# A change to a kernel

A Trainium2 kernel in raw Bass. Each change is traced through the code before it is run; then its result is given, and at the end why.

## The inputs

From the reference program:

~~~python
kernel_name = 'mk_adaln_d2_jaxref_r8_7abfa1'
~~~

The reference program's inputs, by name, type and shape:

~~~text
L0_attn_x: float32 [1, 1024, 256]
L0_attn_Wq: float32 [256, 256]
L0_attn_bq: float32 [256]
L0_attn_Wk: float32 [256, 256]
L0_attn_bk: float32 [256]
L0_attn_Wv: float32 [256, 256]
L0_attn_bv: float32 [256]
L0_attn_Wg: float32 [256, 256]
L0_attn_bg: float32 [256]
L0_attn_Wo: float32 [256, 256]
L0_attn_bo: float32 [256]
L0_ffn_gate_W_packed: int32 [2048, 128]
L0_ffn_gate_scales: float32 [2048, 8]
L0_ffn_up_W_packed: int32 [2048, 128]
L0_ffn_up_scales: float32 [2048, 8]
L0_ffn_down_W_packed: int32 [256, 1024]
L0_ffn_down_scales: float32 [256, 64]
L0_c: float32 [1, 256]
L0_wmod: float32 [256, 1536]
L1_attn_Wq: float32 [256, 256]
L1_attn_bq: float32 [256]
L1_attn_Wk: float32 [256, 256]
L1_attn_bk: float32 [256]
L1_attn_Wv: float32 [256, 256]
L1_attn_bv: float32 [256]
L1_attn_Wo: float32 [256, 256]
L1_attn_bo: float32 [256]
L1_ffn_ln1_w: float32 [256]
L1_ffn_ln2_w: float32 [256]
L1_ffn_Wq: float32 [256, 256]
L1_ffn_Wk: float32 [256, 256]
L1_ffn_Wv: float32 [256, 256]
L1_ffn_Wo: float32 [256, 256]
L1_ffn_A: float32 [256, 16]
L1_ffn_B: float32 [16, 1024]
L1_ffn_W_in_base: float32 [1024, 256]
L1_ffn_W_up_base: float32 [1024, 256]
L1_ffn_W_down: float32 [256, 1024]
L1_c: float32 [1, 256]
L1_wmod: float32 [256, 1536]
~~~

## The kernel

This version passes the check below. Parts that the changes do not touch are left out, as marked.

~~~python
from contextlib import ExitStack
import numpy as np
import concourse.bass as bass
from concourse import mybir
ALU = mybir.AluOpType
ACT = mybir.ActivationFunctionType
AX = mybir.AxisListType.X
F32 = mybir.dt.float32
F32R = mybir.dt.float32r
BF16 = mybir.dt.bfloat16
I32 = mybir.dt.int32
U16 = mybir.dt.uint16
P = 128
T = 1024
D = 256
H = 16
DH = D // H
NT = T // P
KC = D // P
HALF = 512
NH = T // HALF
CHUNK = 64
F0, F1 = 2048, 1024
FC = (F0 // P, F1 // P)
FC_BASE = (0, F0 // P)
R = 16
VW = P + 8
PARTS_ROWS = 96
NEG = -1.0e30
P1 = [(qt, ch) for qt in range(NT) for ch in range(qt // 4 + 1)]
P2 = [(c, kt) for c in range(NH) for kt in range(4 * c + 4)]
GROUPS = H // 4
P1_AHEAD = 56
SPARE = GROUPS * len(P2) - 12
ROWMAX_LAG = 6
def p1_width(qt, ch):
    return min(HALF, (qt + 1) * P - ch * HALF)
def p2_cols(c, kt):
    q0 = max(kt * P, c * HALF)
    return q0, (c + 1) * HALF - q0
def is_diag(c, kt):
    return kt // 4 == c
WT_BANK = (6, 7, 6, 7, 6, 6, 7, 0, 1, 6, 7, 0)
KV_BANK = (2, 3, 6)
RING = 3
# ... lines 46 to 49 left out
    def in_ring(what, i):
        nonlocal used
        b = used % RING
        order.append((what, i, b, holder[b]))
        holder[b] = (what, i)
        used += 1
    def chunks(n):
        nonlocal done
        for _ in range(n):
            if done < total:
                in_ring("max", done)
                done += 1
                if done % len(P1) == ROWMAX_LAG and done > len(P1):
                    in_ring("rowmax", done // len(P1) - 1)
                if done == total:
                    in_ring("rowmax", H - 1)
# ... lines 66 to 93 left out
ORDER = attention_order()
def build(nc, a, out):
    ctx = ExitStack()
    with ctx:
        def sb(name, shape, dt=F32):
            return ctx.enter_context(nc.sbuf_tensor(name, shape, dt))
        def sem(name):
            return ctx.enter_context(nc.semaphore(name))
        def overlay(*groups):
            made, most, size = [], 0, {F32: 4, F32R: 4, I32: 4, BF16: 2, U16: 2}
            for group in groups:
                with ExitStack() as e:
                    made.append([e.enter_context(nc.sbuf_tensor(*x)) for x in group])
                most = max(most, sum(int(np.prod(x[1][1:])) * size[x[2]] for x in group))
            sb("hold_" + groups[0][0][0], [P, most // 4], F32)
            return made
# ... lines 110 to 129 left out
        ((packed, wf_hi, wf_lo, wd, nib, sgn, dbl, r16, gl, it, it_hi, it_lo), (_, v1, g, qT, cum, km), (nat,),
         (qr, kr)) = overlay(
            [("packed", [P, 3 * F0], I32), ("wf_hi", [P, 2, 6 * P], F32R), ("wf_lo", [P, 2, 6 * P], F32R),
             ("wd", [P, 2, 6 * P], F32), ("nib", [P, 2, 3 * P], U16), ("sgn", [P, 2, 3 * P], U16),
             ("dbl", [P, 2, 3 * P], BF16), ("r16", [P, 3 * P], U16), ("gl", [P, 2, HALF], F32),
             ("it", [P, 2, HALF], F32), ("it_hi", [P, 2, HALF], F32R), ("it_lo", [P, 2, HALF], F32R)],
            [("packed_", [P, 3 * F0], I32), ("v1", [P, NT, 2, VW], F32), ("g", [P, NT, D], F32),
             ("qT", [P, KC, T], F32), ("cum", [P, 4, 2, VW], F32), ("km", [P, 2, 2, VW], F32)],
            [("nat", [P, 3 * F0], F32)],
            [("qr", [P, H, T], BF16), ("kr", [P, H, T], BF16)])
        (qk,), (pt,), (parts3,) = overlay([("qk", [P, NT, 2 * D], F32)], [("pt", [P, 4, 2, HALF], F32)],
                                          [("parts3", [P, 2, 3, T], BF16)])
        part_sets = [[parts[:, 0], parts[:, 1], other[:, 0], other[:, 1]] for other in (parts2, parts3)]
        t1 = sb("t1", [P, 2, HALF])
        t2 = sb("t2", [P, 2, HALF])
        osb = t1
        (bqk0, bv0, bg0), (rb,) = overlay(
            [("bqk0", [P, 2 * D], F32), ("bv0", [P, D], F32), ("bg0", [P, D], F32)],
            [("rb", [P, T], F32)])
        bqk1 = sb("bqk1", [P, 2 * D])
        rope_c = sb("rope_c", [P, 2, NT, DH])
        rope_s = sb("rope_s", [P, 2, NT, DH])
        scales = sb("scales", [P, 3, FC[0], 8])
        vec = sb("vec", [P, 7, KC])
        vrow = sb("vrow", [7 * KC, P])
        silc = sb("silc", [P, 2, KC])
        mod = sb("mod", [P, 2, 12])
        onep = sb("onep", [P, 2, 12])
        gate = sb("gate", [P, 2, 12])
        gtmp = sb("gtmp", [P, 3, 2, 12])
        gbo = sb("gbo", [P, 2, KC])
        stats = sb("stats", [P, NT, 6])
        mv = sb("mv", [P, NT, 2])
        ve = sb("ve", [P, NT])
        sd = sb("sd", [P, NT])
        rs = sb("rs", [P, NT])
        ss = sb("ss", [P, NT])
        ident = sb("ident", [P, P])
        identb = sb("identb", [P, P], BF16)
        ones = sb("ones", [P, P])
        bd = sb("bd", [P, VW])
        minus1 = sb("minus1", [P, 1])
        tri = sb("tri", [P, P], BF16)
        rc = sb("rc", [P, 2, 2, 8])
        mx = sb("mx", [P, 2, NT, 2])
        m8 = sb("m8", [P, 2, NT])
        mr = sb("mr", [P, NT])
        m3 = sb("m3", [P, 2, 3, NT], BF16)
        m3T = sb("m3T", [P, 2, P], BF16)
        rd = sb("rd", [P, 4, 4])
        a_nat = sb("a_nat", [P, KC, R])
        a_rep = sb("a_rep", [P, KC, 96])
        a_hi = sb("a_hi", [P, KC, 96], F32R)
        a_lo = sb("a_lo", [P, KC, 96], F32R)
        woa = sb("woa", [P, KC, 96])
        b_raw = sb("b_raw", [P, F1])
        psum = ctx.enter_context(nc.psum_tensor("psum", [P, 8, HALF], F32))
        bank = [psum[:, i, :] for i in range(8)]
        scr = nc.dram_tensor("parts_scratch", [4, P, 3, T], BF16, kind="Internal").ap()
        names = """ld_x ld_vec ld_wmod0 ld_wmod0b ld_raw0 ld_bias ld_rope ld_packed ld_scales ld_wmod1
            ld_raw1 ld_raw2 ld_a ld_b
            idz ident_ok const_ok vp_ones kr_ones a_rep_ok b_zero
            silu_c mod_mm mod_cp mod_1 mod_2 mod_ok vec_t vec_ok s4 nib_ok
            wt_t wt_hi wt_lo
# ... lines 194 to 196 left out
            att_t at_e wo_m ysem bt x_upd
            qt sp_h sp_r sp_m sp_l pw qr_ld0 qr_ld1 qr_ld2 qr_ld3 vp_e
            p1_s p1_mx m_max m_step m_t m_c m_ld0 m_ld1 s2 ex pv ob ot at_r
            u_t ss_ok ss_ve ss_sd ss_rs dg rb_m rb_ok a_f a_hi_s woa_m woa_ok ab
            z_m z_ok ha_m mm_f mm_h mm_ok bst h_f h_hi_s h_ok fs
            dq w_sc wf_t wf_h wf_l g_m u_m gl_s it_s it_h it_l fdn out_done""".split()
        names += [f"nat{i}" for i in range(FC[1])]
        S = {n: sem(n) for n in names}
        block = ctx.enter_context(nc.Block())
        @block.sync
        def _(sp):
            def load(dst, src, s):
                sp.dma_start(dst, src).then_inc(S[s], 16)
# ... lines 210 to 225 left out
            load(bqk1[:, D:2 * D], a["L1_attn_bk"].partition_broadcast(P), "ld_bias")
            load(rope_c[:, :, :, :], a["rope_cos"].rearrange("l (t p) d -> p l t d", p=P), "ld_rope")
            load(rope_s[:, :, :, :], a["rope_sin"].rearrange("l (t p) d -> p l t d", p=P), "ld_rope")
            load(wmod0[:, :, 512:1536], wm0[:, :, 512:1536], "ld_wmod0b")
            load(packed[:, 0:F0].rearrange("p (f k) -> p f k", k=P),
# ... lines 231 to 233 left out
            load(packed[:, 2 * F0:3 * F0].rearrange("p (o k) -> p o k", o=KC),
                 a["L0_ffn_down_W_packed"].rearrange("(o p) k -> p o k", p=P), "ld_packed")
            load(scales[:, 0], a["L0_ffn_gate_scales"].rearrange("(f p) b -> p f b", p=P), "ld_scales")
            load(scales[:, 1], a["L0_ffn_up_scales"].rearrange("(f p) b -> p f b", p=P), "ld_scales")
            for o in range(KC):
                load(scales[:, 2, :, 4 * o:4 * o + 4],
                     a["L0_ffn_down_scales"][o * P:(o + 1) * P, :].rearrange("p (f b) -> p f b", b=4), "ld_scales")
            for i, n in enumerate("qkvo"):
# ... lines 242 to 265 left out
            def row_max(l, h):
                n = H * l + h
                sp.wait_ge(S["m_c"], n + 1)
                sp.dma_start(qr[PARTS_ROWS:PARTS_ROWS + 3, h, :], m3T[0:3 * NT, h % 2, :]
                             ).then_inc(S[f"m_ld{h % 2}"], 16)
# ... lines 271 to 275 left out
            sp.wait_ge(S["s2"], 2 * 2 * GROUPS * len(P2))
            sp.wait_ge(S["p1_s"], 2 * H * len(P1))
            for f in range(FC[1]):
                for m, n in enumerate(["W_in_base", "W_up_base"]):
# ... lines 280 to 289 left out
        def _(pe):
            def mm3(dst, st_hi, st_lo, mv_hi, mv_lo, first, last):
                pe.matmul(dst, st_hi, mv_hi, start=first, stop=False)
                pe.matmul(dst, st_hi, mv_lo, start=False, stop=False)
                return pe.matmul(dst, st_lo, mv_hi, start=False, stop=last)
            def weight(i, src, split_before=0):
                b = bank[WT_BANK[i]]
                if split_before:
                    pe.wait_ge(S["wt_lo"], split_before)
                for kc in range(KC):
                    for o in range(KC):
                        m = pe.transpose(b[:, kc * D + o * P:kc * D + (o + 1) * P],
                                         src[:, o, kc * P:(kc + 1) * P], ident[:, :])
                m.then_inc(S["wt_t"], 1)
            def layer_norm(n):
                for u in range(4):
                    half, dt = divmod(u, 2)
                    pe.wait_ge(S["ln_xn"], 8 * n + 4 * half + 4)
                    if n == 1 and u == 3:
                        pe.wait_ge(S["mod_cp"], 4)
                    for j in range(4):
                        m = pe.transpose(bank[u][:, j * P:(j + 1) * P],
                                         xn[:, 4 * half + j, dt * P:(dt + 1) * P], ident[:, :])
                    m.then_inc(S["ln_t"], 1)
            def token_major(t, dst, c0, c1):
                for kc in range(KC):
                    m = mm3(dst, h_hi[:, kc, t * P:(t + 1) * P], h_lo[:, kc, t * P:(t + 1) * P],
                            w_hi[:, kc, c0:c1], w_lo[:, kc, c0:c1], kc == 0, kc == KC - 1)
                return m
            def attention_transposes(k):
                for u in range(4):
                    half, dt = divmod(u, 2)
                    pe.wait_ge(S["att_w"], 8 * k + (4 * half + 4 if k == 0 else 8))
                    for j in range(4):
                        m = pe.transpose(bank[(6, 7, 0, 1)[u]][:, j * P:(j + 1) * P],
                                         att[:, 4 * half + j, dt * P:(dt + 1) * P], ident[:, :])
                    m.then_inc(S["att_t"], 1)
            def out_projection(k):
                for u in range(4):
                    half, dt = divmod(u, 2)
                    pe.wait_ge(S["at_e"], 4 * k + 2 * half + 2)
                    for kc in range(KC):
                        m = pe.matmul(bank[2 + u][:, :], woT[k][:, kc, dt * P:(dt + 1) * P],
                                      attT[k][:, kc, half * HALF:(half + 1) * HALF],
                                      start=kc == 0, stop=kc == KC - 1)
                    m.then_inc(S["wo_m"], 1)
            def update(r):
                for v in range(4):
                    pe.wait_ge(S["ysem"], 4 * r + 2 * (v // 2) + 2)
                    if v >= 2:
                        pe.wait_ge(S["x_upd"], 4 * r + v - 1)
                    for j in range(2):
                        for dt in range(KC):
                            m = pe.transpose(bank[6 + v % 2][:, j * D + dt * P:j * D + (dt + 1) * P],
                                             y[:, dt, (2 * v + j) * P:(2 * v + j + 1) * P], ident[:, :])
                    m.then_inc(S["bt"], 1)
# ... lines 346 to 363 left out
            def mlp_in(f, n):
                i, half = divmod(n, 2)
                N = 2 * FC_BASE[f] + n
# ... lines 367 to 389 left out
            def mlp_down(f, n):
                i, half = divmod(n, 2)
                N = 2 * FC_BASE[f] + n
                b = i % 2
                pe.wait_ge(S["it_l"], N + 1)
                for dt in range(KC):
                    w = slice(4 * P + dt * P, 4 * P + (dt + 1) * P)
                    m = mm3(bank[2 * half + dt][:, :], wf_hi[:, b, w], wf_lo[:, b, w],
                            it_hi[:, N % 2, :], it_lo[:, N % 2, :], i == 0, i == FC[f] - 1)
                m.then_inc(S["fdn"], 1)
            def mlp(f):
                units = 2 * FC[f]
                for n in range(units + 1):
                    if n < units:
                        mlp_in(f, n)
                    if n >= 1:
                        mlp_down(f, n - 1)
                    if n % 2 == 0 and n // 2 + 1 < FC[f]:
                        mlp_weights(f, n // 2 + 1)
# ... lines 409 to 411 left out
            def modulation(wmod, l, b, j):
                for kc in range(KC):
                    m = pe.matmul(bank[b][:, j:j + 1], wmod[:, kc, j * P:(j + 1) * P], silc[:, l, kc:kc + 1],
                                  start=kc == 0, stop=kc == KC - 1)
                return m
# ... lines 417 to 441 left out
            def q_transpose(t):
                pe.wait_ge(S["el_f"], t + 1)
                if t >= 2:
                    pe.wait_ge(S["q_e"], t - 1)
                elif t == 0:
                    pe.wait_ge(S["ln_f"], 4)
                for dt in range(KC):
                    m = pe.transpose(bank[t % 2][:, dt * P:(dt + 1) * P], qk[:, t, dt * P:(dt + 1) * P], ident[:, :])
                m.then_inc(S["q_t"], 1)
            def kv_chunk(c):
                t, r = divmod(c, 2)
                rows = slice(CHUNK * r, CHUNK * (r + 1))
                pe.wait_ge(S["el_f"], t + 1)
                if c == 3:
                    pe.wait_ge(S["cu"], 1)
                elif c > 3:
                    pe.wait_ge(S["kmd"], c - 3)
                for f in range(2):
                    m = pe.matmul(bank[KV_BANK[c % 3]][:, f * VW:(f + 1) * VW],
                                  qk[rows, t, D + f * P:D + (f + 1) * P], v1[rows, t, f, :], start=True, stop=True)
                m.then_inc(S["kv"], 1)
            def out_chunk(c):
                t, r = divmod(c, 2)
                rows = slice(CHUNK * r, CHUNK * (r + 1))
                pe.wait_ge(S["cu"], c + 1)
                pe.wait_ge(S["q_e"], t + 1)
                if r == 0 and t >= 2:
                    pe.wait_ge(S["ca"], t - 1)
                for f in range(2):
                    m = pe.matmul(bank[4 + t % 2][rows, f * VW:(f + 1) * VW],
                                  qT[:, f, c * CHUNK:(c + 1) * CHUNK], cum[:, c % 4, f, :], start=True, stop=True)
                m.then_inc(S["oc"], 1)
# ... lines 474 to 528 left out
            for w in range(8):
# ... lines 530 to 533 left out
                for j in range(4):
                    c0 = is_k * D + dt * P
                    m = pe.transpose(bank[w % 4][:, j * P:(j + 1) * P], qk[:, 4 * half + j, c0:c0 + P], ident[:, :])
                m.then_inc(S["qt"], 1)
            def attention(l):
                pe.wait_ge(S["sp_r"], 8 * l + 8)
                pe.wait_ge(S["vp_e"], 8 * l + 8)
                pe.wait_ge(S["kr_ones"], 1)
                pe.wait_ge(S["const_ok"], 1)
                def bank_free(before):
                    if before is None:
                        return
                    what, i = before
                    if what == "max":
                        pe.wait_ge(S["p1_mx"], H * len(P1) * l + i + 1)
                    elif what == "rowmax":
                        pe.wait_ge(S["m_c"], H * l + i + 1)
                    else:
                        pe.wait_ge(S["att_w"], 8 * (l + 1) + i + 1)
                for what, i, *at in ORDER:
                    if what == "max":
                        n = H * len(P1) * l + i
                        h, (qt, ch) = i // len(P1), P1[i % len(P1)]
                        w = p1_width(qt, ch)
                        diag = ch == qt // 4
                        if i % (4 * len(P1)) == 0:
                            pe.wait_ge(S[f"qr_ld{h // 4}"], 16 * 12 * (l + 1))
                        bank_free(at[1])
                        b = bank[at[0]]
                        m = pe.matmul(b[:, 0:w], qr[0:PARTS_ROWS, h, qt * P:(qt + 1) * P],
                                      kr[0:PARTS_ROWS, h, ch * HALF:ch * HALF + w], start=True, stop=not diag)
                        if diag:
                            m = pe.matmul(b[:, w - P:w], identb[:, :], tri[:, :], start=False, stop=True)
                        m.then_inc(S["p1_s"], 1)
                    elif what == "rowmax":
                        n = H * l + i
                        pe.wait_ge(S["m_step"], 4 * n + 4)
                        bank_free(at[1])
                        pe.transpose(bank[at[0]][:, :].bitcast(BF16)[0:3 * NT, 0:P],
                                     m3[:, i % 2, :, :].rearrange("p a b -> p (a b)"), identb[:, :]
                                     ).then_inc(S["m_t"], 1)
                    elif what == "score":
                        gp, s = divmod(i, len(P2))
                        n = 2 * (GROUPS * len(P2) * l + i) + at[0]
                        q0, w = p2_cols(*P2[s])
                        kt = P2[s][1]
                        for j in range(2):
                            h = 4 * gp + 2 * at[0] + j
                            if s == 0:
                                pe.wait_ge(S[f"m_ld{h % 2}"], 16 * (8 * l + h // 2 + 1))
                            if j == 0 and 2 * i + at[0] >= 2:
                                pe.wait_ge(S["ex"], n - 1)
                            m = pe.matmul(bank[4 + 2 * at[0] + j][:, 0:w], kr[0:PARTS_ROWS + 3, h, kt * P:(kt + 1) * P],
                                          qr[0:PARTS_ROWS + 3, h, q0:q0 + w], start=True, stop=not is_diag(*P2[s]))
                            if is_diag(*P2[s]):
                                m = pe.matmul(bank[4 + 2 * at[0] + j][:, 0:P], tri[:, :], identb[:, :],
                                              start=False, stop=True)
                        m.then_inc(S["s2"], 1)
                    elif what == "value":
                        gp, s = divmod(i, len(P2))
                        n = 2 * (GROUPS * len(P2) * l + i) + at[0]
                        c, kt = P2[s]
                        q0, w = p2_cols(c, kt)
                        pe.wait_ge(S["ex"], n + 1)
                        if kt == 0 and 8 * l + 2 * gp + c:
                            pe.wait_ge(S["ob"], 8 * l + 2 * gp + c)
                        for j in range(2 * at[0], 2 * at[0] + 2):
                            m = pe.matmul(bank[3][32 * j:32 * j + 32, q0 - c * HALF:q0 - c * HALF + w],
                                          vp[:, kt, 4 * gp + j, :], pt[:, n % 4, j % 2, 0:w],
                                          start=kt == 0, stop=kt == 4 * c + 3)
                        m.then_inc(S["pv"], 1)
                    elif what == "out":
                        n = 8 * l + i
                        pe.wait_ge(S["ob"], n + 1)
                        bank_free(at[1])
                        for j in range(4):
                            m = pe.transpose(bank[at[0]][:, j * P:(j + 1) * P], osb[:, n % 2, j * P:(j + 1) * P], ident[:, :])
                        m.then_inc(S["ot"], 1)
                pe.wait_ge(S["p1_mx"], H * len(P1) * (l + 1))
            attention(0)
            attention_transposes(1)
# ... lines 615 to 640 left out
            for half in range(2):
                pe.wait_ge(S["dg"], 4 * half + 4)
                pe.matmul(bank[4 + half][:, :], ones[:, :], t1[:, half, :], start=True, stop=True
                          ).then_inc(S["rb_m"], 1)
            for w in range(8):
# ... lines 646 to 650 left out
                for kc in range(KC):
                    c0 = is_k * D + dt * P
                    m = mm3(bank[w % 4][:, :], w_hi[:, kc, c0:c0 + P], w_lo[:, kc, c0:c0 + P],
                            h_hi[:, kc, tok], h_lo[:, kc, tok], kc == 0, kc == KC - 1)
                m.then_inc(S["qt"], 1)
            pe.wait_ge(S["rb_ok"], 2)
            for t in range(NT):
# ... lines 658 to 683 left out
        def _(act):
            def weight_hi(i, dst, off):
                act.wait_ge(S["wt_t"], i + 1)
                act.copy(dst[:, :, off:off + D], bank[WT_BANK[i]][:, :].rearrange("p (c k) -> p c k", c=KC)
                         ).then_inc(S["wt_hi"], 1)
            def layer_norm_std(n):
                act.wait_ge(S["ln_ve"], n + 1)
                act.activation(sd[:, :], ve[:, :], ACT.Sqrt).then_inc(S["ln_sd"], 1)
            def layer_norm_mod(n):
                l, second = divmod(n, 2)
                act.wait_ge(S["mod_ok"], (1, 2, 3, 3)[n])
                for u in range(4):
                    half, dt = divmod(u, 2)
                    act.wait_ge(S["ln_t"], 4 * n + u + 1)
                    act.activation(hT[:, dt, half * HALF:(half + 1) * HALF], bank[u][:, :], ACT.Identity,
                                   scale=onep[:, l, 6 * second + 2 + dt:6 * second + 3 + dt],
                                   bias=mod[:, l, 6 * second + dt:6 * second + dt + 1]).then_inc(S["ln_f"], 1)
            def attention_out(k):
                for u in range(4):
                    half, dt = divmod(u, 2)
                    act.wait_ge(S["att_t"], 4 * k + u + 1)
                    b, dst = bank[(6, 7, 0, 1)[u]], attT[k][:, dt, half * HALF:(half + 1) * HALF]
                    if k == 1:
                        q = act.activation(dst, b[:, :], ACT.Identity, bias=vec[:, 3, dt:dt + 1])
                    else:
                        q = act.copy(dst, b[:, :])
                    q.then_inc(S["at_e"], 1)
            def projected(k):
                act.wait_ge(S["mod_ok"], k + 2)
                for u in range(4):
                    half, dt = divmod(u, 2)
                    act.wait_ge(S["wo_m"], 4 * k + u + 1)
                    act.activation(y[:, dt, half * HALF:(half + 1) * HALF], bank[2 + u][:, :], ACT.Identity,
                                   scale=gate[:, k, 4 + dt:5 + dt], bias=gbo[:, k, dt:dt + 1]).then_inc(S["ysem"], 1)
            def v_copy(l):
                for t in range(NT):
                    act.wait_ge(S["vj"], 8 * (l + 1) + t + 1)
                    if l == 0 and t == 0:
                        act.wait_ge(S["vp_ones"], 1)
                    act.copy(vp[:, t, :, 0:DH], bank[5 + 2 * (t % 2)][:, 0:D].rearrange("p (h d) -> p h d", h=H)
                             ).then_inc(S["vp_e"], 1)
            def split(l):
                def middle(w):
                    act.wait_ge(S["sp_r"], 8 * l + w + 1)
                    n, half = divmod(w, 2)
                    act.copy(part_sets[l][n][:, (1, 2)[n % 2], half * HALF:(half + 1) * HALF], rest[:, w % 2, :]
                             ).then_inc(S["sp_m"], 1)
                for w in range(9):
                    if w < 8:
                        n, half = divmod(w, 2)
                        act.wait_ge(S["qt"], 8 * l + w + 1)
                        if l == 1:
                            act.wait_ge(S["pw"], 16 * (n + 1))
# ... lines 737 to 740 left out
            def mlp_operand_hi(u):
                half, dt = divmod(u, 2)
                act.wait_ge(S["h_f"], u + 1)
                act.copy(h_hi[:, dt, half * HALF:(half + 1) * HALF], t2[:, u % 2, :]).then_inc(S["h_hi_s"], 1)
            def attention(l):
                for what, i, *at in ORDER:
# ... lines 747 to 765 left out
                    elif what == "copy":
                        n = 8 * l + i
                        gp, c = divmod(i, 2)
                        act.wait_ge(S["pv"], 2 * (GROUPS * len(P2) * l + gp * len(P2) + (4 if c == 0 else 12)))
                        if n >= 2:
                            act.wait_ge(S["ot"], n - 1)
                        act.copy(osb[:, n % 2, :], bank[3][:, :]).then_inc(S["ob"], 1)
            def mlp_weights_hi(f, i):
                n = FC_BASE[f] + i
                if n >= 2:
                    act.wait_ge(S["fdn"], 2 * (n - 1))
                for k, (b, c0, c1) in enumerate([(6, 0, 512), (7, 512, 768)]):
                    act.wait_ge(S["wf_t"], 2 * n + k + 1)
                    act.copy(wf_hi[:, i % 2, c0:c1], bank[b][:, 0:c1 - c0]).then_inc(S["wf_h"], 1)
            def mlp(f, func):
                units = 2 * FC[f]
                for n in range(units + 1):
                    N = 2 * FC_BASE[f] + n
# ... lines 784 to 822 left out
            for u in range(4):
                half, dt = divmod(u, 2)
                act.wait_ge(S["fdn"], 2 * FC[0] - 1 + half)
                act.activation(y[:, dt, half * HALF:(half + 1) * HALF], bank[u][:, :], ACT.Identity,
                               scale=gate[:, 0, 10 + dt:11 + dt]).then_inc(S["ysem"], 1)
            layer_norm_std(2)
            layer_norm_mod(2)
# ... lines 830 to 865 left out
            for u in range(4):
                half, dt = divmod(u, 2)
                act.wait_ge(S["fs"], u + 1)
                act.activation(y[:, dt, half * HALF:(half + 1) * HALF], hT[:, dt, half * HALF:(half + 1) * HALF],
                               ACT.Identity, scale=gate[:, 1, 10 + dt:11 + dt]).then_inc(S["ysem"], 1)
        @block.vector
        def _(ve_):
            dve = ve_
            def weight_lo(i, n, off):
                dve.wait_ge(S["wt_hi"], i + 1)
                dve.tensor_tensor(w_lo[:, :, off:off + D], bank[WT_BANK[i]][:, :].rearrange("p (c k) -> p c k", c=KC),
                                  w_hi[:, :, off:off + D].bitcast(F32), ALU.subtract).then_inc(S["wt_lo"], 1)
            def layer_norm_stats(n, t0):
                for t in range(t0, t0 + 2):
                    if n == 0:
                        dve.wait_ge(S["ld_x"], 32)
                    else:
                        dve.wait_ge(S["x_upd"], 4 * (n - 1) + t // 2 + 1)
                    dve.bn_stats(stats[:, t, :], x[:, t, :]).then_inc(S["ln_stats"], 1)
                for t in range(max(t0 - 2, 0), NT if t0 == NT - 2 else t0):
                    dve.wait_ge(S["ln_stats"], 8 * n + t + 1)
                    dve.bn_aggr(mv[:, t, :], stats[:, t, :]).then_inc(S["ln_mv"], 1)
            def layer_norm(n):
                dve.wait_ge(S["ln_mv"], 8 * n + 8)
                dve.tensor_scalar(ve[:, :], mv[:, :, 1], 1e-5, None, ALU.add).then_inc(S["ln_ve"], 1)
                dve.wait_ge(S["ln_sd"], n + 1)
                dve.reciprocal(rs[:, :], sd[:, :]).then_inc(S["ln_rs"], 1)
                dve.wait_ge(S["ln_rs"], n + 1)
                for t in range(NT):
                    dve.tensor_scalar(xn[:, t, :], x[:, t, :], mv[:, t, 0:1], rs[:, t:t + 1],
                                      ALU.subtract, ALU.mult).then_inc(S["ln_xn"], 1)
# ... lines 897 to 909 left out
            def modulation_copy(i, l, b, c0, c1):
                dve.wait_ge(S["mod_mm"], i + 1)
                dve.tensor_copy(mod[:, l, c0:c1], bank[b][:, c0:c1]).then_inc(S["mod_cp"], 1)
            def modulation_first():
                modulation_copy(0, 0, 5, 0, 4)
                dve.wait_ge(S["mod_cp"], 1)
                dve.tensor_scalar(onep[:, 0, 0:4], mod[:, 0, 0:4], 1.0, None, ALU.add).then_inc(S["mod_ok"], 1)
            def modulation_rest(l):
                dve.wait_ge(S["mod_cp"], 2 * l + 2)
# ... lines 919 to 922 left out
                dve.wait_ge(S["mod_1"], 3 * l + 1)
                dve.tensor_tensor(gtmp[:, 2, l, :], gtmp[:, 1, l, :], mod[:, l, :], ALU.max).then_inc(S["mod_1"], 1)
                dve.wait_ge(S["mod_1"], 3 * l + 2)
                dve.tensor_scalar(gtmp[:, 1, l, :], gtmp[:, 2, l, :], 0.25, None, ALU.max).then_inc(S["mod_1"], 1)
                dve.wait_ge(S["mod_1"], 3 * l + 3)
                dve.scalar_tensor_tensor(gate[:, l, :], gtmp[:, 0, l, :], -1.0, gtmp[:, 1, l, :], ALU.add, ALU.mult
# ... lines 929 to 933 left out
            def pairs(ap, l, i):
                if l == 0:
                    return ap.rearrange("p (h j two) -> p h j two", h=2 * H, two=2)[:, :, :, i]
                return ap.rearrange("p (h two j) -> p h two j", h=2 * H, two=2)[:, :, i, :]
            def rope_cos(l, t):
                dve.wait_ge(S["qk_b"], 8 * l + t + 1)
                if t >= 2:
                    dve.wait_ge(S["el_f" if l == 0 else "rp_add"], t - 1 if l == 0 else 8 + t - 1)
                dve.tensor_tensor(t1[:, t % 2, :].rearrange("p (h d) -> p h d", d=DH),
                                  qk[:, t, :].rearrange("p (h d) -> p h d", d=DH),
                                  rope_c[:, l, t, :].unsqueeze(1).to_broadcast([P, 2 * H, DH]), ALU.mult
                                  ).then_inc(S["rp_t1"], 1)
            def rope_add(l, t):
                dve.wait_ge(S["rp_t1"], 8 * l + t + 1)
                dve.wait_ge(S["rp_t2"], 8 * l + t + 1)
                dve.scalar_tensor_tensor(qk[:, t, :], t1[:, t % 2, :], 1.0 - l, t2[:, t % 2, :], ALU.add, ALU.add
                                         ).then_inc(S["rp_add"], 1)
            def update(r):
                dve.wait_ge(S["ln_xn"], 8 * (r + 1))
                for v in range(4):
                    dve.wait_ge(S["bt"], 4 * r + v + 1)
                    dve.tensor_tensor(x[:, 2 * v:2 * v + 2, :], bank[6 + v % 2][:, :].rearrange("p (t d) -> p t d", t=2),
                                      x[:, 2 * v:2 * v + 2, :], ALU.add).then_inc(S["x_upd"], 1)
                    if r < 3 and v >= 1:
                        layer_norm_stats(r + 1, 2 * v - 2)
                if r < 3:
                    layer_norm_stats(r + 1, 6)
# ... lines 961 to 976 left out
            def scaled_product(u, w, f_sem, ok_sem, ok_base):
                half, dt = divmod(u, 2)
                tok = slice(half * HALF, (half + 1) * HALF)
                dve.wait_ge(S["rb_ok"], half + 1)
                if u >= 2:
                    dve.wait_ge(S[ok_sem], ok_base + u - 1)
                dve.scalar_tensor_tensor(t2[:, u % 2, :], hT[:, dt, tok], vec[:, w, dt:dt + 1], rb[:, tok],
                                         ALU.mult, ALU.mult).then_inc(S[f_sem], 1)
            def scaled_low(u, hi_sem, ok_sem):
                half, dt = divmod(u, 2)
                tok = slice(half * HALF, (half + 1) * HALF)
                dve.wait_ge(S[hi_sem], u + 1)
                dve.tensor_tensor(h_lo[:, dt, tok], t2[:, u % 2, :], h_hi[:, dt, tok].bitcast(F32),
                                  ALU.subtract).then_inc(S[ok_sem], 1)
            def low_rank_halves():
                dve.wait_ge(S["a_rep_ok"], 2)
                dve.tensor_copy(a_hi[:, :, :], a_rep[:, :, :]).then_inc(S["ab"], 1)
                dve.wait_ge(S["ab"], 1)
                dve.tensor_tensor(a_lo[:, :, :], a_rep[:, :, :], a_hi[:, :, :].bitcast(F32), ALU.subtract
                                  ).then_inc(S["ab"], 1)
                dve.wait_ge(S["ld_b"], 48)
                dve.wait_ge(S["pw"], 16 * 8)
                dve.tensor_copy(b_hi[0:96, :], b_raw[0:96, :]).then_inc(S["bst"], 1)
                dve.wait_ge(S["bst"], 1)
                dve.tensor_tensor(b_hi[32:64, :], b_raw[32:64, :], b_hi[32:64, :].bitcast(F32), ALU.subtract
                                  ).then_inc(S["bst"], 1)
            def mlp_operands(k):
                if k == 0:
                    dve.wait_ge(S["vj"], 24)
                    low_rank_halves()
                elif k <= 8 and k % 2 == 1:
                    scaled_product(k // 2, 6, "h_f", "h_ok", 0)
                elif k <= 8:
                    scaled_low(k // 2 - 1, "h_hi_s", "h_ok")
            def attention(l):
                for what, i, *at in ORDER:
                    if what == "max":
                        n = H * len(P1) * l + i
                        h, (qt, ch) = i // len(P1), P1[i % len(P1)]
                        dve.wait_ge(S["p1_s"], n + 1)
                        if i % len(P1) == 0 and H * l + h >= 2:
                            dve.wait_ge(S["m_max"], H * l + h - 1)
                        dve.tensor_reduce(mx[:, h % 2, qt, ch:ch + 1], bank[at[0]][:, 0:p1_width(qt, ch)], AX, ALU.max
                                          ).then_inc(S["p1_mx"], 1)
                        if i % len(P1) == len(P1) - 1:
                            dve.wait_ge(S["p1_mx"], n + 1)
                            if H * l + h >= 2:
                                dve.wait_ge(S["m_step"], 4 * (H * l + h - 1))
                            dve.tensor_reduce(m8[:, h % 2, :], mx[:, h % 2, :, :], AX, ALU.max).then_inc(S["m_max"], 1)
                    elif what == "score" and l == 1 and at[0] == 0 and i >= SPARE:
                        mlp_operands(i - SPARE)
                    elif what == "out":
                        gp, c = divmod(i, 2)
                        n = 8 * l + i
                        dve.wait_ge(S["ot"], n + 1)
                        if n:
                            dve.wait_ge(S["att_w"], 8 + n)
                        b = bank[at[0]][:, :].rearrange("p (t h d) -> p t h d", t=4, h=4)
                        dve.reciprocal(rd[:, :, :], b[:, :, :, DH]).then_inc(S["at_r"], 1)
                        dve.wait_ge(S["at_r"], n + 1)
                        dve.tensor_tensor(att[:, 4 * c:4 * c + 4, 4 * gp * DH:4 * (gp + 1) * DH].rearrange(
                            "p t (h d) -> p t h d", h=4), b[:, :, :, 0:DH],
                            rd[:, :, :].unsqueeze(3).to_broadcast([P, 4, 4, DH]), ALU.mult).then_inc(S["att_w"], 1)
            def dequantise_bits(i):
                g2 = packed[:, 0:2 * F0].bitcast(U16).rearrange("p (m f k two) -> p m f k two", m=2, f=FC[0], two=2)
# ... lines 1042 to 1055 left out
            def dequantise_value(i):
                dve.wait_ge(S["dq"], 5 * i + 2)
                dve.tensor_scalar(nib[:, :, :], nib[:, :, :], 0x3E00, None, ALU.bitwise_or).then_inc(S["dq"], 1)
                dve.wait_ge(S["dq"], 5 * i + 3)
                dve.tensor_scalar(dbl[:, :, :], nib[:, :, :].bitcast(BF16), 2.0, -0.25, ALU.mult, ALU.add
                                  ).then_inc(S["dq"], 1)
                dve.wait_ge(S["dq"], 5 * i + 4)
                dve.tensor_tensor(dbl[:, :, :], dbl[:, :, :], nib[:, :, :].bitcast(BF16), ALU.min
                                  ).then_inc(S["dq"], 1)
                dve.wait_ge(S["dq"], 5 * i + 5)
                dve.tensor_tensor(nib[:, :, :], dbl[:, :, :].bitcast(U16), sgn[:, :, :], ALU.bitwise_or
                                  ).then_inc(S["nib_ok"], 1)
            def mlp_weights_lo(f, i):
                n = FC_BASE[f] + i
                if n >= 2:
                    dve.wait_ge(S["fdn"], 2 * (n - 1))
                for k, (b, c0, c1) in enumerate([(6, 0, 512), (7, 512, 768)]):
                    dve.wait_ge(S["wf_h"], 2 * n + k + 1)
                    dve.tensor_tensor(wf_lo[:, i % 2, c0:c1], bank[b][:, 0:c1 - c0],
                                      wf_hi[:, i % 2, c0:c1].bitcast(F32), ALU.subtract).then_inc(S["wf_l"], 1)
            def mlp(f):
                units = 2 * FC[f]
                for n in range(units):
                    N = 2 * FC_BASE[f] + n
# ... lines 1080 to 1086 left out
                    if f == 0 and n // 2 + 2 < FC[f]:
                        (dequantise_bits, dequantise_value)[n % 2](n // 2 + 2)
            dve.memset(mx[:, :, :, :], -3.0e38)
            dve.memset(ones[:, :], 1.0)
            for t0 in range(0, NT, 2):
# ... lines 1092 to 1100 left out
            def elu_add(t):
                dve.wait_ge(S["el_ex"], t + 1)
                dve.scalar_tensor_tensor(qk[:, t, :], t1[:, t % 2, :], 1.0, qk[:, t, :], ALU.min, ALU.max
                                         ).then_inc(S["el_f"], 1)
            for s in range(NT + 2):
# ... lines 1106 to 1111 left out
                if s < NT:
                    dve.wait_ge(S["vj"], s + 1)
                    vg = bank[5 + 2 * (s % 2)]
                    dve.tensor_tensor(v1[:, s, :, 0:P], vg[:, 0:D].rearrange("p (f k) -> p f k", f=2),
                                      bv0[:, :].rearrange("p (f k) -> p f k", f=2), ALU.add).then_inc(S["v_b"], 1)
                    dve.tensor_tensor(g[:, s, :], vg[:, D:2 * D], bg0[:, :], ALU.add).then_inc(S["g_b"], 1)
                    rope_cos(0, s)
                if 1 <= s <= NT:
                    rope_add(0, s - 1)
            def denominators(t):
                dve.wait_ge(S["oc"], 2 * t + 2)
                if t:
                    dve.wait_ge(S["cr"], t)
                b = bank[4 + t % 2][:, 0:2 * VW].rearrange("p (f e) -> p f e", f=2)
                dve.tensor_scalar(rc[:, 0, :, :], b[:, :, P:VW], 1e-6, None, ALU.add).then_inc(S["cd"], 1)
            def reciprocals(t):
                dve.wait_ge(S["cd"], t + 1)
                if t:
                    dve.wait_ge(S["ca"], t)
                dve.reciprocal(rc[:, 1, :, :], rc[:, 0, :, :]).then_inc(S["cr"], 1)
            def normalise(t):
                dve.wait_ge(S["cr"], t + 1)
                b = bank[4 + t % 2][:, 0:2 * VW].rearrange("p (f e) -> p f e", f=2)
                dve.tensor_tensor(att[:, t, :].rearrange("p (f h d) -> p f h d", f=2, h=8),
                                  b[:, :, 0:P].rearrange("p f (h d) -> p f h d", h=8),
                                  rc[:, 1, :, :].unsqueeze(3).to_broadcast([P, 2, 8, DH]), ALU.mult
                                  ).then_inc(S["ca"], 1)
            modulation_copy(1, 0, 3, 4, 12)
            dve.wait_ge(S["const_ok"], 1)
            for c in range(16):
# ... lines 1142 to 1147 left out
                dve.tensor_tensor(dst, b, bd[:, :].unsqueeze(1).to_broadcast([P, 2, VW]), ALU.mult
                                  ).then_inc(S["cu" if c == 0 else "kmd"], 1)
                if tile is not None:
                    reciprocals(tile)
# ... lines 1152 to 1165 left out
            dve.wait_ge(S["ld_scales"], 64)
            dve.tensor_scalar(scales[:, :, :, :], scales[:, :, :, :], 4.0, None, ALU.mult).then_inc(S["s4"], 1)
            dve.wait_ge(S["ld_packed"], 48)
            dve.wait_ge(S["att_w"], 8)
# ... lines 1170 to 1186 left out
            for s in range(NT + 1):
                if s < NT:
                    dve.wait_ge(S["pj"], 8 + s + 1)
                    dve.tensor_tensor(qk[:, s, :], bank[4 + 2 * (s % 2)][:, :], bqk1[:, :], ALU.add
                                      ).then_inc(S["qk_b"], 1)
                    rope_cos(1, s)
# ... lines 1193 to 1201 left out
            dve.wait_ge(S["ss_ok"], 8)
            dve.tensor_scalar(ve[:, :], ss[:, :], 1.0 / D, 1e-6, ALU.mult, ALU.add).then_inc(S["ss_ve"], 1)
            dve.wait_ge(S["ss_sd"], 1)
            dve.reciprocal(rs[:, :], sd[:, :]).then_inc(S["ss_rs"], 1)
# ... lines 1206 to 1229 left out
            for u in range(4):
                half, dt = divmod(u, 2)
                dve.wait_ge(S["fdn"], 2 * (FC[0] + FC[1]) - 1 + half)
                tok = slice(half * HALF, (half + 1) * HALF)
                dve.tensor_tensor(hT[:, dt, tok], bank[u][:, :], hT[:, dt, tok], ALU.add).then_inc(S["fs"], 1)
            update(3)
        @block.gpsimd
        def _(pool):
            pool.memset(ident[:, :], 0.0).then_inc(S["idz"], 1)
            pool.memset(bd[:, :], 1.0).then_inc(S["idz"], 1)
            pool.memset(minus1[:, :], -1.0)
            pool.memset(tri[:, :], 0.0).then_inc(S["idz"], 1)
            pool.wait_ge(S["idz"], 3)
            pool.affine_select(out=ident[:, :], in_=ident[:, :], compare_op=ALU.not_equal, fill=1.0, base=0,
                               pattern=[[-1, P]], channel_multiplier=1).then_inc(S["ident_ok"], 1)
            pool.wait_ge(S["ident_ok"], 1)
            pool.tensor_scalar(identb[:, :], ident[:, :], 1.0, None, ALU.mult).then_inc(S["ident_ok"], 1)
            blocks = bd[:, 0:P].rearrange("p (h d) -> p h d", d=DH)
            pool.affine_select(out=blocks, in_=blocks, compare_op=ALU.is_ge, fill=0.0, base=0,
                               pattern=[[-DH, 8], [0, DH]], channel_multiplier=1).then_inc(S["idz"], 1)
            pool.affine_select(out=bd[:, P:VW], in_=bd[:, P:VW], compare_op=ALU.is_ge, fill=0.0, base=0,
                               pattern=[[-DH, 8]], channel_multiplier=1).then_inc(S["idz"], 1)
            pool.affine_select(out=tri[:, :], in_=tri[:, :], compare_op=ALU.is_ge, fill=NEG, base=0,
                               pattern=[[-1, P]], channel_multiplier=1).then_inc(S["idz"], 1)
            pool.wait_ge(S["idz"], 6)
            pool.affine_select(out=blocks, in_=blocks, compare_op=ALU.is_ge, fill=0.0, base=DH - 1,
                               pattern=[[DH, 8], [0, DH]], channel_multiplier=-1)
            pool.affine_select(out=bd[:, P:VW], in_=bd[:, P:VW], compare_op=ALU.is_ge, fill=0.0, base=DH - 1,
                               pattern=[[DH, 8]], channel_multiplier=-1).then_inc(S["const_ok"], 1)
            pool.memset(b_raw[0:96, :], 0.0).then_inc(S["b_zero"], 1)
            pool.memset(a_rep[:, :, :], 0.0).then_inc(S["a_rep_ok"], 1)
            def rope_sin(l, t):
                pool.wait_ge(S["qk_b"], 8 * l + t + 1)
                if t >= 2:
                    pool.wait_ge(S["el_f" if l == 0 else "rp_add"], t - 1 if l == 0 else 8 + t - 1)
                for i in range(2):
                    if l == 0:
                        v = [z.rearrange("p (h j two) -> p h two j", h=2 * H, two=2) for z in (t2[:, t % 2, :], qk[:, t, :])]
                        s = rope_s[:, l, t, :].rearrange("p (j two) -> p two j", two=2)[:, i, :]
                    else:
                        v = [z.rearrange("p (h two j) -> p h two j", h=2 * H, two=2) for z in (t2[:, t % 2, :], qk[:, t, :])]
                        s = rope_s[:, l, t, :].rearrange("p (two j) -> p two j", two=2)[:, i, :]
                    q = pool.tensor_tensor(v[0][:, :, i, :], v[1][:, :, 1 - i, :],
                                           s.unsqueeze(1).to_broadcast([P, 2 * H, DH // 2]), ALU.mult)
# ... lines 1274 to 1286 left out
            def mlp(f):
                def scale(i):
                    pool.wait_ge(S["nib_ok"], i + 1)
                    if i >= 2:
                        pool.wait_ge(S["wf_t"], 2 * (i - 1))
                    for m in range(3):
                        src = nib[:, :, m * P:(m + 1) * P].bitcast(BF16).rearrange("p n (b j) -> p b j n", b=8)
                        q = pool.tensor_tensor(
                            wd[:, i % 2, m * D:(m + 1) * D].rearrange("p (b j n) -> p b j n", b=8, n=2), src,
                            scales[:, m, i, :].unsqueeze(2).unsqueeze(3).to_broadcast([P, 8, 16, 2]), ALU.mult)
                    q.then_inc(S["w_sc"], 1)
                if f == 0:
                    scale(0)
                    scale(1)
                    pool.wait_ge(S["mod_mm"], 4)
                    pool.wait_ge(S["wt_t"], 5)
                    pool.memset(vp[:, :, :, :], 1.0).then_inc(S["vp_ones"], 1)
                for n in range(2 * FC[f]):
                    N = 2 * FC_BASE[f] + n
# ... lines 1306 to 1310 left out
                    if n % 2 == 1 and f == 0 and n // 2 + 2 < FC[f]:
                        scale(n // 2 + 2)
            pool.wait_ge(S["s4"], 1)
            mlp(0)
            for t in range(NT):
                rope_sin(1, t)
            pool.wait_ge(S["rp_t2"], 16)
            pool.memset(kr[PARTS_ROWS:PARTS_ROWS + 3, :, :].bitcast(F32),
                        float(np.array([0xBF80BF80], np.uint32).view(np.float32)[0])).then_inc(S["kr_ones"], 1)
            pool.wait_ge(S["kr_ones"], 1)
# ... lines 1321 to 1340 left out
def rope_tables():
    f = np.float32
    cos, sin = np.zeros((2, T, DH), f), np.zeros((2, T, DH), f)
    inv = (f(1.0) / np.power(f(10000.0), np.arange(0, DH, 2, dtype=f) / f(DH))).astype(f)
    ang = np.arange(T, dtype=f)[:, None] * inv[None, :]
    cos[0, :, 0::2] = cos[0, :, 1::2] = np.cos(ang)
    sin[0, :, 0::2], sin[0, :, 1::2] = -np.sin(ang), np.sin(ang)
    theta = np.power(f(10000.0), f(-2.0) * np.arange(DH // 2, dtype=f) / f(DH)).astype(f)
    ang = np.arange(1, T + 1, dtype=f)[:, None] * theta[None, :]
    cos[1, :, :8] = cos[1, :, 8:] = np.cos(ang)
    sin[1, :, :8], sin[1, :, 8:] = -np.sin(ang), np.sin(ang)
    return cos, sin
_INS = ["L0_attn_x", "L0_attn_Wq", "L0_attn_bq", "L0_attn_Wk", "L0_attn_bk", "L0_attn_Wv", "L0_attn_bv", "L0_attn_Wg",
# ... lines 1354 to 1358 left out
def kernel(**inputs):
# ... lines 1360 to 1367 left out
    for name, arr in [*given.items(), ("rope_cos", cos), ("rope_sin", sin)]:
        arrays[f"in_{name}"] = arr
        args[name] = nc.dram_tensor(f"in_{name}", arr.shape, _mybir.dt.from_np(arr.dtype), kind="ExternalInput").ap()
    out = nc.dram_tensor("out_0", (1, T, D), _mybir.dt.float32, kind="ExternalOutput").ap()
# ... lines 1372 to 1375 left out
~~~

## The check

Each version is built for the chip and then run in the instruction-level simulator with its race detector on. The run must end, and the outputs must be finite and agree with the reference within bounds. A version can fail by a data race, a semaphore race, a deadlock, NaN or inf, wrong values, a read of memory that it has not written, or a refusal by the build. The simulator fills memory that was never written with NaN and refuses most reads of bytes that still belong to an earlier tile.

## Change 1, to the kernel above

~~~diff
--- before.py
+++ after.py
@@ -150,6 +150,9 @@
         rope_c = sb("rope_c", [P, 2, NT, DH])
         rope_s = sb("rope_s", [P, 2, NT, DH])
         scales = sb("scales", [P, 3, FC[0], 8])
+        dump = [z[:, :].bitcast(BF16)[:, 0:HALF] for z in (
+            scales[:, :, :, :].rearrange("p a b c -> p (a b c)"), rope_c[:, :, :, :].rearrange("p a b c -> p (a b c)"),
+            rope_s[:, :, :, :].rearrange("p a b c -> p (a b c)"))]
         vec = sb("vec", [P, 7, KC])
         vrow = sb("vrow", [7 * KC, P])
         silc = sb("silc", [P, 2, KC])
@@ -169,7 +172,7 @@
         ones = sb("ones", [P, P])
         bd = sb("bd", [P, VW])
         minus1 = sb("minus1", [P, 1])
-        tri = sb("tri", [P, P], BF16)
+        tri = sb("tri", [P, HALF], BF16)
         rc = sb("rc", [P, 2, 2, 8])
         mx = sb("mx", [P, 2, NT, 2])
         m8 = sb("m8", [P, 2, NT])
@@ -555,16 +558,13 @@
                         n = H * len(P1) * l + i
                         h, (qt, ch) = i // len(P1), P1[i % len(P1)]
                         w = p1_width(qt, ch)
-                        diag = ch == qt // 4
                         if i % (4 * len(P1)) == 0:
                             pe.wait_ge(S[f"qr_ld{h // 4}"], 16 * 12 * (l + 1))
                         bank_free(at[1])
                         b = bank[at[0]]
-                        m = pe.matmul(b[:, 0:w], qr[0:PARTS_ROWS, h, qt * P:(qt + 1) * P],
-                                      kr[0:PARTS_ROWS, h, ch * HALF:ch * HALF + w], start=True, stop=not diag)
-                        if diag:
-                            m = pe.matmul(b[:, w - P:w], identb[:, :], tri[:, :], start=False, stop=True)
-                        m.then_inc(S["p1_s"], 1)
+                        pe.matmul(b[:, 0:w], qr[0:PARTS_ROWS, h, qt * P:(qt + 1) * P],
+                                  kr[0:PARTS_ROWS, h, ch * HALF:ch * HALF + w], start=True, stop=True
+                                  ).then_inc(S["p1_s"], 1)
                     elif what == "rowmax":
                         n = H * l + i
                         pe.wait_ge(S["m_step"], 4 * n + 4)
@@ -586,7 +586,7 @@
                             m = pe.matmul(bank[4 + 2 * at[0] + j][:, 0:w], kr[0:PARTS_ROWS + 3, h, kt * P:(kt + 1) * P],
                                           qr[0:PARTS_ROWS + 3, h, q0:q0 + w], start=True, stop=not is_diag(*P2[s]))
                             if is_diag(*P2[s]):
-                                m = pe.matmul(bank[4 + 2 * at[0] + j][:, 0:P], tri[:, :], identb[:, :],
+                                m = pe.matmul(bank[4 + 2 * at[0] + j][:, 0:P], tri[:, HALF - P:HALF], identb[:, :],
                                               start=False, stop=True)
                         m.then_inc(S["s2"], 1)
                     elif what == "value":
@@ -1016,8 +1016,16 @@
                         dve.wait_ge(S["p1_s"], n + 1)
                         if i % len(P1) == 0 and H * l + h >= 2:
                             dve.wait_ge(S["m_max"], H * l + h - 1)
-                        dve.tensor_reduce(mx[:, h % 2, qt, ch:ch + 1], bank[at[0]][:, 0:p1_width(qt, ch)], AX, ALU.max
-                                          ).then_inc(S["p1_mx"], 1)
+                        w = p1_width(qt, ch)
+                        if ch == qt // 4:
+                            if n >= 3:
+                                dve.wait_ge(S["p1_mx"], n - 2)
+                            dve.tensor_tensor_reduce(out=dump[n % 3][:, 0:w], in0=bank[at[0]][:, 0:w], in1=tri[:, HALF - w:HALF],
+                                                     scale=1.0, scalar=-3.0e38, op0=ALU.add, op1=ALU.max,
+                                                     accum_out=mx[:, h % 2, qt, ch:ch + 1]).then_inc(S["p1_mx"], 1)
+                        else:
+                            dve.tensor_reduce(mx[:, h % 2, qt, ch:ch + 1], bank[at[0]][:, 0:w], AX, ALU.max
+                                              ).then_inc(S["p1_mx"], 1)
                         if i % len(P1) == len(P1) - 1:
                             dve.wait_ge(S["p1_mx"], n + 1)
                             if H * l + h >= 2:
@@ -1249,7 +1257,7 @@
                                pattern=[[-DH, 8], [0, DH]], channel_multiplier=1).then_inc(S["idz"], 1)
             pool.affine_select(out=bd[:, P:VW], in_=bd[:, P:VW], compare_op=ALU.is_ge, fill=0.0, base=0,
                                pattern=[[-DH, 8]], channel_multiplier=1).then_inc(S["idz"], 1)
-            pool.affine_select(out=tri[:, :], in_=tri[:, :], compare_op=ALU.is_ge, fill=NEG, base=0,
+            pool.affine_select(out=tri[:, HALF - P:HALF], in_=tri[:, HALF - P:HALF], compare_op=ALU.is_ge, fill=NEG, base=0,
                                pattern=[[-1, P]], channel_multiplier=1).then_inc(S["idz"], 1)
             pool.wait_ge(S["idz"], 6)
             pool.affine_select(out=blocks, in_=blocks, compare_op=ALU.is_ge, fill=0.0, base=DH - 1,
~~~

### Trace

1. The hunks in order.
   - a) `dump` is added: three BF16 views, 512 columns each, over `scales`, `rope_c` and `rope_s`.
   - b) `tri` grows from [128,128] to [128,512] BF16.
   - c) The PE "max" unit loses the diagonal mask matmul and `diag`. The one matmul left has `start=True, stop=True` and increments `p1_s`.
   - d) The score mask reads `tri[:, 384:512]`.
   - e) The DVE "max" unit on a diagonal tile becomes `tensor_tensor_reduce` (bank + `tri`, output to `dump[n % 3]`, max to `mx`), with a wait `p1_mx >= n - 2`. Other tiles keep `tensor_reduce`.
   - f) The Pool `affine_select` covers only `tri[:, 384:512]`.

2. Sizes of the views. `scales` is [P,3,16,8]: 384 fp32, or 768 BF16 elements, and the slice takes 512. `rope_c` and `rope_s` are [P,2,8,16]: 256 fp32, or exactly 512 BF16 elements. The widest write is w = 512. Each view stays inside its row and keeps partitions on dim 0.

3. Is `scales` still needed when dumps begin? Its writers are five or so DMAs on `ld_scales` (DVE waits 64) and the DVE multiply that signals `s4`. Its printed reader is Pool `scale(i)`, reached from `mlp(f)` only under `f == 0`, for i = 0..15. Each `scale(i)` signals `w_sc`. The weight path (`wf_t`, `wf_h`, `wf_l`) and `mlp_down` follow, then `fdn`. The ACT `y` update waits `fdn` at 2*16-1+half = 31, 32, then come `ysem`, the transposes, `x_upd`, the layer norm and the `pj` projection. DVE waits `pj` 8+s+1 before the second rope. The PE wait inside `mlp_weights` is left out, but the last chunk's product needs the scaled weights. The first dump write, n = 0, comes after all of that in the DVE queue. The `ld_` loads shown for scales are only L0's, so no later load lands there.

4. Are the rope tables still needed? Readers are `rope_cos(l, t)` on DVE and `rope_sin(l, t)` on Pool for l = 0 and 1. The l = 1 calls precede `attention(0)`, since that attention consumes the roped `qk`. The closing lines are in `rope_add(1, t)`: `dve.wait_ge(S["rp_t1"], 8 * l + t + 1)` and the same for `rp_t2`. At t = 7 both waits are for 16, so DVE itself has observed every table read before the "max" loop. The `attention(1)` phase gets Q and K straight from `mm3` products with no printed rope call, so overwritten tables do no harm there. One gap: the line in which `rope_sin` attaches its increment is left out. The printed Pool wait `rp_t2 >= 16` before the `kr` memset shows a total of 16.

5. Write-after-write on `dump`.
   - n = 0, 1, 2: three different buffers, no wait. n = 0 writes the `scales` view, n = 1 `rope_c`, n = 2 `rope_s`.
   - n = 3: buffer 0, waits `p1_mx >= 1`, which is the completion of unit 0.
   - A middle trip, i = 5: P1 = (0,0),(1,0),(2,0),(3,0),(4,0),(4,1),(5,0),(5,1),..., so unit 5 is (4,1), diagonal. Buffer 2 was last written by unit 2 (qt = 2, diagonal), and the wait is `p1_mx >= 3`.
   - Unit 8 is (6,0), off diagonal, and writes no dump. Unit 11 is (7,1), buffer 2, and waits 9. The earlier buffer-2 writer is unit 5, which is older and so covered.
   - Layer 1: n starts at 16*12 = 192, and the count continues from 192 completions. The last, n = 383, waits 381.
   Could the wait never be met? The three units it refers to are earlier in the same DVE queue and none depends on unit n, so it always is. Only DVE increments `p1_mx`, one per unit in either branch, so the totals used by `bank_free` and the final PE wait `H * len(P1) * (l + 1)` hold.

6. Is the mask the same? Before, `identb.T @ tri` added `tri` to columns w-128..w. The value is 0 where partition >= column and -1e30 otherwise. For a diagonal tile, w = 128*(qt % 4 + 1): 128, 256, 384, 512. The new operand `tri[:, HALF - w:HALF]` has w columns, and its last 128 are the triangle. For qt = 0 that is 384:512, triangle only. For qt = 3 it is 0:512, with 384 zero columns first. For qt = 4, ch = 1, w = min(512, 640-512) = 128, which is right. With base 0 and pattern step -1 the column index counts from the slice start, so the triangle is unmoved. The score mask reads the same 128 columns.

7. Who writes `tri[:, 0:384]`? `pool.memset(tri[:, :], 0.0)` covers all 512 columns and signals `idz`; `wait_ge(idz, 3)` precedes the select. The select signals `idz`, and Pool waits for 6 before the op that signals `const_ok`. DVE, a new reader of `tri`, has its own printed `dve.wait_ge(S["const_ok"], 1)` before the chunk loop of layer 0. PE keeps its `const_ok` wait in `attention`. The memset and the select are thus ordered before both readers.

8. Legality of the new instruction. in0 is fp32 in PSUM, in1 is BF16 in SBUF: one PSUM tensor input, as the Trainium skill's PSUM page permits at most for VectorE. There is one SBUF tensor input, so the hang for two SBUF inputs in different quadrants does not arise. Output and accumulator both go to SBUF: BF16 `dump` and fp32 `mx`. The narrow-write rule concerns PSUM only. The accumulation is a max into fp32, not a low-precision sum. The Trainium skill gives no signature for `tensor_tensor_reduce`; the keywords used (`scale`, `scalar`, `op0`, `op1`, `accum_out`) cannot be confirmed from the page.

9. Value of the result. With scale 1.0 and start -3.0e38, the result is the max of (score + mask). A masked entry near -1e30 never wins, as each row has its own diagonal key. Were the max taken after BF16 rounding, the error would be a small relative shift of a stabiliser that enters numerator and denominator of the softmax alike; the "out" unit divides by the sum. BF16 holds -1e30, so no inf appears in `dump`.

10. Reads and writes of `mx`. The h % 2 slot is freed by `m_max >= H*l + h - 1` at the head's first unit. The m8 reduction waits `p1_mx >= n + 1` at the head's last unit, and the increment sits on the instruction that writes the accumulator. Column ch = 1 for qt < 4 keeps the -3.0e38 memset.

11. PE side of a bank. The removed second matmul carried the increment; it now sits on the only matmul, with `start=True, stop=True`, so no group stays open. `bank_free` waits for `p1_mx`, whose increment comes with the end of the new DVE read. No two engines share the bank at the same time. `identb` and `tri` are still used by the score units, whose waits stay.

12. Space. `tri` grows by 768 bytes per partition. Allocation lines are left out, so the total cannot be formed. Aliasing `dump` onto dead tables suggests that room is short, but the growth is small.

13. Weighing. No ordering or value fault was found. The riskiest new access is the first dump write over `rope_s`, read by Pool; the `rp_t2` wait in `rope_add(1, 7)` closes it. Remaining risk is a refusal of the instruction form or of the extra bytes. The forecast is a pass.

Verdict before the run: it passes the check (chance of passing: 79 in 100).

### Result

The version passed the check. It also gave the right result on a Trainium2 chip.

## Why change 1 passed

A near version failed with a data race:

~~~text
RaceCondition: Single-core race (core 0)
WRITE(dump) without proper synchronization with prior op WRITE(dump) which is DVE instruction #508, but this WRITE is only synchronized with DVE instructions through #505.
Prior Instruction I-7507 : DVE TENSOR_TENSOR_REDUCE_ADD_MAX wait:S[p1_s]>=1 out=[dt.bfloat16@dump_set:[[512, 128], [1, 128]], dt.float32@mx_set:[[32, 128], [1, 1]]] in=[dt.float32@psum_set:[[4096, 128], [1, 128]], dt.bfloat16@tri_set+384:[[512, 128], [1, 128]], -300000000000000000000000000000000000000, 1] isa_opcode=174 verify=True op_name=TENSOR_TENSOR_REDUCE_ADD_MAX rd1_en=True subdim=0 shape=CustomDveShape.TTSS imm2=0.0 row=1 perf_max=0 stateful=False 
[cut]
~~~

From that version to this one:

~~~diff
--- before.py
+++ after.py
@@ -151,4 +151,7 @@
         rope_s = sb("rope_s", [P, 2, NT, DH])
         scales = sb("scales", [P, 3, FC[0], 8])
+        dump = [z[:, :].bitcast(BF16)[:, 0:HALF] for z in (
+            scales[:, :, :, :].rearrange("p a b c -> p (a b c)"), rope_c[:, :, :, :].rearrange("p a b c -> p (a b c)"),
+            rope_s[:, :, :, :].rearrange("p a b c -> p (a b c)"))]
         vec = sb("vec", [P, 7, KC])
         vrow = sb("vrow", [7 * KC, P])
@@ -171,5 +174,4 @@
         minus1 = sb("minus1", [P, 1])
         tri = sb("tri", [P, HALF], BF16)
-        dump = sb("dump", [P, HALF], BF16)
         rc = sb("rc", [P, 2, 2, 8])
         mx = sb("mx", [P, 2, NT, 2])
@@ -1017,5 +1019,7 @@
                         w = p1_width(qt, ch)
                         if ch == qt // 4:
-                            dve.tensor_tensor_reduce(out=dump[:, 0:w], in0=bank[at[0]][:, 0:w], in1=tri[:, HALF - w:HALF],
+                            if n >= 3:
+                                dve.wait_ge(S["p1_mx"], n - 2)
+                            dve.tensor_tensor_reduce(out=dump[n % 3][:, 0:w], in0=bank[at[0]][:, 0:w], in1=tri[:, HALF - w:HALF],
                                                      scale=1.0, scalar=-3.0e38, op0=ALU.add, op1=ALU.max,
                                                      accum_out=mx[:, h % 2, qt, ch:ch + 1]).then_inc(S["p1_mx"], 1)
~~~

The easiest place to break is the throwaway output. Each diagonal unit writes a `dump`, and neighbouring units run on the same engine with no wait between their outputs. Two parts keep it right: the buffer is `dump[n % 3]`, and `dve.wait_ge(S["p1_mx"], n - 2)` runs for `n >= 3`. The last possible writer of that buffer is unit n-3, and its completion brings `p1_mx` to n-2.

The near version had one `dump` and no such wait. Its message names a WRITE(dump) against DVE instruction #508, with synchronization only through #505. The prior op waits `S[p1_s]>=1` and reads 128 columns, so it is unit 0. The second write is cut off; likely it is unit 1, also diagonal. The deciding rule comes from the message: program order on DVE does not count as ordering two writes.

The new homes must also be dead. `scales` is read by `scale(i)` only for `f == 0`, and the MLP result feeds the attention that follows. The rope tables are last used at l = 1, where `rope_add` waits `rp_t1` and `rp_t2` up to 16. For `tri`, the full memset and DVE's `const_ok` wait cover the new read.

No printed line reads `dump`, and the Trainium skill calls VectorE's queue strict FIFO, so harm from the near version on a chip is doubtful; not run.

The trace in hindsight. The forecast was right. Step 5 decided it: unit 3 waits 1, unit 5 waits 3, unit 11 waits 9 and unit 383 waits 381, all of which recount correctly.

Step 3 is false in "five or so DMAs on `ld_scales`": there are four, gate, up and two for down, which gives the 64 that DVE waits for. Step 5 is loose in "the three units it refers to": the wait for `n - 2` completions covers all units 0 to n-3, not three, though all of them are earlier in the DVE queue, so its conclusion stands. 

Step 4 rested on left-out lines: where `rope_add(1, t)` is called and where `rp_t2` is incremented. Step 3 leaned on the left-out `mlp_weights` wait.

The result settles step 8's doubt over the form of `tensor_tensor_reduce` and step 12's doubt over space. The chip run showed the right result as well.

To carry over. When a fused reduction gains an output that nothing reads, check that write against earlier writes of the same bytes, even on one engine: match the buffer rotation to the awaited count, and check that reused bytes have had their last reader.
